# A change to a kernel

A Trainium2 kernel in raw Bass. Each change is traced through the code before it is run; then its result is given, and at the end why.

## The inputs

From the reference program:

~~~python
kernel_name = 'mk_lm_tower_d1_tok_ids4096_r4_ade688'
~~~

The reference program's inputs, by name, type and shape:

~~~text
x: int32 [16, 512]
L0_tok_W: float32 [1024, 4100]
L0_tok_b: float32 [1024]
L0_attn_Win: float32 [128, 1024]
L0_attn_bin: float32 [128]
L0_attn_ln1_w: float32 [4, 128]
L0_attn_ln1_b: float32 [4, 128]
L0_attn_phz_re: float32 [4, 128]
L0_attn_phz_im: float32 [4, 128]
L0_attn_lc_re: float32 [4, 128]
L0_attn_lc_im: float32 [4, 128]
L0_attn_sc_lin: float32 [4, 128]
L0_attn_ln2_w: float32 [4, 128]
L0_attn_ln2_b: float32 [4, 128]
L0_attn_W1: float32 [4, 512, 128]
L0_attn_b1: float32 [4, 512]
L0_attn_W2: float32 [4, 128, 512]
L0_attn_b2: float32 [4, 128]
L0_attn_lnl_w: float32 [128]
L0_attn_lnl_b: float32 [128]
L0_attn_Wout: float32 [1024, 128]
L0_attn_bout: float32 [1024]
L0_ffn_W: float32 [1024, 1024]
L0_ffn_bias: float32 [1024]
L0_ffn_A: float32 [16, 16, 1024]
L0_ffn_Bf: float32 [16, 1024, 16]
L0_ffn_coeffs: float32 [16]
L0_ffn_scales: float32 [16]
~~~

## The kernel

This version passes the check below. Parts that the changes do not touch are left out, as marked.

~~~python
import concourse.bass as bass
from concourse import mybir
from contextlib import ExitStack
P = 128
ABSMAX = bass.bass_isa.ReduceOp.absmax
VOCAB, DIM, DFF, DEPTH = 1024, 128, 512, 4
NSEQ, SEQ = 16, 512
ORDER = 4
EXP = 16 * 16
TILES = NSEQ * SEQ // P
TPS = SEQ // P
STEPS = 2 * TPS
ROUNDS = NSEQ // 2
ROWS = ORDER * (VOCAB + 1)
EPS = 1e-5
ZUP = 256.0
WUP = 4096.0
PCOLS = {}
_at = 0
for _n, _w in (("ln1_w", 4), ("ln1_b", 4), ("phz_re", 4), ("phz_im", 4), ("lc_re", 4), ("lc_im", 4),
               ("sc_lin", 4), ("ln2_w", 4), ("ln2_b", 4), ("b2", 4), ("b1", 16), ("lnl_w", 1),
               ("lnl_b", 1), ("tok_b", 8), ("coeffs", 2), ("scales", 2)):
    PCOLS[_n] = (_at, _w)
    _at += _w
PWIDTH = _at
def program(nc, idx, tok_wt, tok_w, cols, tok_b, win, bin_, w1t, w2t, woutt, bout, ffn_wt, ffn_bias,
# ... lines 27 to 29 left out
    ALU, ACT, AX = mybir.AluOpType, mybir.ActivationFunctionType, mybir.AxisListType
    HV = VOCAB // 2
    VC = VOCAB // P
    FC = DFF // P
    KC = EXP // P
    ctx = ExitStack()
    with ctx:
        def sb(name, shape, dt=f32):
            return ctx.enter_context(nc.sbuf_tensor(name, shape, dt))
        def pb(name, shape, dt=f32):
            return ctx.enter_context(nc.psum_tensor(name, shape, dt))
        def sem(name):
            return ctx.enter_context(nc.semaphore(name))
# ... lines 43 to 50 left out
        w1h = sb("w1h", [P, DEPTH * DFF], f16)
        w1l = sb("w1l", [P, DEPTH * DFF], f16)
        w2 = sb("w2", [P, DEPTH, FC, DIM])
        woh = sb("woh", [P, VOCAB], f16)
        wol = sb("wol", [P, VOCAB], f16)
# ... lines 56 to 63 left out
        G = sb("G", [P, STEPS, VOCAB])
# ... lines 65 to 78 left out
        AR = sb("AR", [P, 3 * VOCAB])
# ... lines 80 to 82 left out
        ezT = [sb("ezT0", [P, 2, VOCAB], f16), sb("ezT1", [P, 2, VOCAB], f16)]
        oh = sb("oh", [P, HV])
        st = {n: sb("st_" + n, [P, TPS, 12]) for n in "cfle"}
        mv = {n: sb("mv_" + n, [P, TPS, 2]) for n in "cfle"}
# ... lines 87 to 90 left out
        TC = pb("TC", [P, SEQ])
        TF = pb("TF", [P, SEQ])
        F1 = [pb("F1a", [P, SEQ]), pb("F1b", [P, SEQ])]
        FO = pb("FO", [P, VOCAB])
        FW = pb("FW", [P, VOCAB])
        wblk = [[H1[:, 4 * b + 2 * n:4 * b + 2 * n + 2, :].rearrange("p a b -> p (a b)").rearrange("p (v j) -> p v j", v=4)
                 for n in range(2)] for b in range(2)]
        ptT = [fg[:, n, :] for n in range(2)]
        pt_rows = [fz[:, :].rearrange("p (t d) -> p t d", t=4), fy[:, :].rearrange("p (t d) -> p t d", t=4)]
        win_sb = conv[:, 4:6, :].rearrange("p a b -> p (a b)")
        winT = ezT[0][:, :, :].rearrange("p a b -> p (a b)").bitcast(f32).rearrange("p (v d) -> p v d", v=VC)
        w1f = w2[:, :, :, :].rearrange("p a b c -> p (a b c)")
        bh, wof, bfs = G[:, 5, 0:HV].bitcast(bf16), G[:, 6, :], G[:, 7, :]
        la = AR[:, 0:2 * VOCAB].rearrange("p (k i) -> p k i", k=KC)
        lb = [AR[:, 2 * VOCAB:3 * VOCAB], ezT[1][:, :, :].rearrange("p a b -> p (a b)").bitcast(f32)]
        wsum = [ezT[0][:, :, :].rearrange("p a b -> p (a b)").bitcast(f32), H1[:, STEPS - 1, :]]
        tmp = [conv[:, 2 * n:2 * n + 2, :].rearrange("p a b -> p (a b)").rearrange("p (l m) -> p l m", l=DEPTH) for n in range(2)]
        lnlb = lzf[:, :]
        weff = we[:, :, :, :].rearrange("p v h o -> p (v h o)").bitcast(f32).rearrange("p (v o) -> p v o", v=VC)
        def S(n, w=DEPTH):
            return sm[:, n:n + w]
        mag2, mag, rad, inv, cs1, sn1, t1, t2, t3, u0r, u0i = (S(4 * n) for n in range(11))
        cm, sm_ = S(44), S(48)
        wmax, wsc, wds = S(52, 3), S(56, 3), S(60, 3)
        bp4, lw = S(64, 1), S(66, 2)
        wmaxp = S(70, 3)
        stw, mvw = S(74, 12), S(86, 2)
        t4 = S(88)
        dmax, dmaxp, wpart = S(92, 3), S(96, 3), S(100, 4)
        bmask, smask = S(104, 3), S(108, 3)
        sparts = S(112, 4)
        def pcol(name, n=0, w=1):
            return par[:, PCOLS[name][0] + n:PCOLS[name][0] + n + w]
        s_par, s_idx, s_rows, s_win, s_w1, s_wo, s_w2, s_weff, s_lora, s_bo = (
            sem(n) for n in ("par_in", "idx_in", "rows_in", "win_in", "w1_in", "wo_in", "w2_in",
                             "ffnw_in", "lora_in", "bout_in"))
        s_wblk = [[sem("wblk_in%d%d" % (b, n)) for n in range(2)] for b in range(2)]
        s_tb, s_bf = sem("tok_b_in"), sem("ffn_bias_in")
        s_const = sem("consts")
        s_idx2 = sem("idx_offset")
        s_dv = sem("dve_setup")
        s_lo_chain = sem("vector_setup_chain")
        s_pl = sem("pool_setup")
        s_rad = sem("radius")
        s_pmag = sem("magnitude")
        s_winc, s_winp, s_winT, s_bpp, s_bp = (sem(n) for n in (
            "win_centred", "win_transposed", "win_t_copied", "bp_product", "bp_done"))
        s_ptp, s_pte, s_ptt, s_ptr = (sem(n) for n in (
            "ptab_product", "ptab_evacuated", "ptab_turned", "ptab_rows"))
        s_ptd = [sem("ptab_out0"), sem("ptab_out1")]
        s_ptl = sem("ptab_out_last")
        s_b1m, s_bom, s_lom = sem("b1_product"), sem("bo_product"), sem("lora_product")
        s_lbs, s_lad, s_max, s_red = sem("lora_b_weighted"), sem("lora_added"), sem("wmax_part"), sem("wmax_all")
        s_hi, s_lo, s_whi, s_wlo = sem("w_hi"), sem("w_lo"), sem("dense_hi"), sem("dense_lo")
        s_fill = sem("g_filled")
        s_scaled = sem("w_scale")
        s_setup = sem("vector_ready")
        s_gT, s_gP = sem("g_token_sum"), sem("g_projected_sum")
        s_ix, s_mv = sem("idx_now_ready"), sem("h1_moved")
        i_st, i_mv, i_ve, i_rs, i_h = (sem("in_" + n) for n in ("stats", "meanvar", "vareps", "rstd", "h"))
        c_st, c_mv, c_ve, c_rs, c_z, c_zT, c_x, c_rot, c_scan, c_prod, c_y, c_yT, c_h = (sem("conv_" + n) for n in (
            "stats", "meanvar", "vareps", "rstd", "z", "zT", "x", "rot", "scan", "prod", "y", "yT", "h"))
        f_st, f_mv, f_ve, f_rs, f_z, f_zT, f_zh, f_zl, f_f1, f_g, f_f2, f_y, f_yT, f_h = (sem("ffn_" + n) for n in (
            "stats", "meanvar", "vareps", "rstd", "z", "zT", "zh", "zl", "f1", "g", "f2", "y", "yT", "h"))
        l_st, l_mv, l_ve, l_rs, l_z, l_zT, l_zh, l_zl = (sem("last_" + n) for n in (
            "stats", "meanvar", "vareps", "rstd", "z", "zT", "zh", "zl"))
        e_wo, e_h2, e_st, e_mv, e_ve, e_rs, e_z, e_zh, e_zl, e_T, e_mm, e_out = (sem("end_" + n) for n in (
            "wo", "h2", "stats", "meanvar", "vareps", "rstd", "z", "zh", "zl", "turned", "mm", "out"))
        s_out = [sem("out_dma0"), sem("out_dma1")]
        s_out_b = sem("out_dma_second_half")
        def after(eng, s, v):
            if not (isinstance(v, int) and v <= 0):
                eng.wait_ge(s, v)
        def held(eng, v):
            return v if isinstance(v, int) else eng.to_reg(v)
        class Round:
            def __init__(self, p):
                n = p if isinstance(p, int) else 3
                self.p = p
                self.layers = n < ROUNDS
                self.first, self.n = n == 0, n
            def lora(self, k):
                return 2 * (k - 3) if self.first and 3 <= k < 3 + VC // 2 else None
            def ffn(self, k):
                return 0 <= STEPS * self.n + k - 1 < STEPS * ROUNDS
            def end(self, k):
                return self.n >= 1 and k < STEPS
            def end_mm(self, k):
                return 0 <= STEPS * (self.n - 1) + k - 1 < TILES
            def end_late(self, k):
                return 0 <= STEPS * (self.n - 1) + k - 2 < TILES
            def gather(self, k):
                return STEPS <= STEPS * self.n + 7 + k < TILES
            def stats(self, k):
                return STEPS <= STEPS * self.n + 6 + k < TILES
            def stats_at(self, k):
                return [n for n in ((0, 1), (), *((m,) for m in range(2, STEPS)))[k] if self.stats(n)] if k < STEPS else []
            def last(self, k):
                return k < 2 and self.n >= 1
            def steps(self):
                return STEPS + 2 if self.n == ROUNDS else STEPS
        def rounds(eng, body):
            body(Round(0))
            body(Round(1))
            with eng.Fori(2, ROUNDS - 1) as p:
                body(Round(p))
            body(Round(ROUNDS - 1))
            body(Round(ROUNDS))
        block = ctx.enter_context(nc.Block())
        @block.sync
        def _(sp):
            tokv = tok_w.rearrange("(v p) j -> p v j", p=P)
            def block_in(b):
                n = 512 if b < 8 else ROWS - 8 * 512
                for half in range(2):
                    if b >= 2:
                        sp.wait_ge(s_ptp, 2 * (b - 2) + half + 1)
                    sp.dma_start(wblk[b % 2][half][:, :, 0:n], tokv[:, 4 * half:4 * half + 4, 512 * b:512 * b + n]).then_inc(s_wblk[b % 2][half], 16)
            def rows_out(b):
                sp.wait_ge(s_ptr, b + 1)
                sp.dma_start(ptab[bass.ds(512 * b, 512), :].rearrange("(t p) d -> p t d", p=P), pt_rows[b % 2]).then_inc(s_ptd[b % 2], 16)
# ... lines 212 to 216 left out
            sp.dma_start(bin_row[:, :], bin_.partition_broadcast(P)).then_inc(s_rows, 16)
            sp.dma_start(bfs, ffn_bias.partition_broadcast(P)).then_inc(s_bf, 16)
            sp.dma_start(w1f, w1t).then_inc(s_w1, 16)
            block_in(1)
            sp.dma_start(wof, woutt).then_inc(s_wo, 16)
            sp.dma_start(bo_row[:, :], bout.partition_broadcast(P)).then_inc(s_bo, 16)
            for b in range(9):
                if b + 2 < 9:
                    block_in(b + 2)
                if b >= 1:
                    rows_out(b - 1)
            sp.wait_ge(s_ptr, 9)
            sp.dma_start(ptab[8 * 512:ROWS, :], pt_rows[0][0:ROWS - 8 * 512, 0, :]).then_inc(s_ptl, 16)
            sp.wait_ge(s_lo, 1)
            sp.dma_start(w2[:, :, :, :], w2t).then_inc(s_w2, 16)
            sp.dma_start(la, lora_a).then_inc(s_lora, 16)
            for q in range(KC):
                sp.dma_start(lb[q], lora_bt[:, q, :]).then_inc(s_lora, 16)
            sp.dma_start(weff[:, :, :], ffn_wt).then_inc(s_weff, 16)
            def body(r):
                for k in range(r.steps()):
                    if r.end_late(k):
                        tau = STEPS * (r.p - 1) + k - 2
                        sp.wait_ge(e_out, 2 * tau + 2)
                        sp.dma_start(out[bass.ds(tau * P, P), HV:VOCAB], oh[:, :]).then_inc(s_out_b, 16)
                    if r.end_mm(k):
                        tau = STEPS * (r.p - 1) + k - 1
                        sp.wait_ge(e_out, 2 * tau + 1)
                        sp.dma_start(out[bass.ds(tau * P, P), 0:HV], h2[(k - 1) % 2][:, 0:HV]).then_inc(s_out[(k - 1) % 2], 16)
            rounds(sp, body)
            sp.wait_ge(s_out[0], 16 * TILES // 2)
# ... lines 248 to 251 left out
            sp.wait_ge(s_ptl, 16)
        @block.gpsimd
        def _(pool):
            nc.gpsimd.memset(ident[:, :], 0.0).then_inc(s_pl, 1)
            nc.gpsimd.memset(eps_t[:, :], EPS)
            nc.gpsimd.memset(mhalf[:, :], -0.5).then_inc(s_const, 1)
            pool.wait_ge(s_pl, 1)
            nc.gpsimd.affine_select(out=ident[:, :], in_=ident[:, :], compare_op=ALU.not_equal, fill=1.0, base=0,
                                    pattern=[[-1, P]], channel_multiplier=1).then_inc(s_const, 1)
            def gather_tok(slot, ix, k):
                nc.gpsimd.indirect_dma_start(G[:, slot, :], None, tok_wt, bass.IndirectOffsetOnAxis(ap=ix[:, k:k + 1].bitcast(u32), axis=0),
                                             compute_op=ALU.add).then_inc(s_gT, 16)
            def gather_proj(slot, ix, first, rows=ROWS):
                nc.gpsimd.indirect_dma_start(pacc[:, slot, :], None, ptab[0:rows, :], bass.IndirectOffsetOnAxis(ap=ix.bitcast(u32), axis=0),
                                             compute_op=ALU.bypass if first else ALU.add).then_inc(s_gP, 16)
            nc.gpsimd.memset(t4, 0.5).then_inc(s_pl, 1)
            pool.wait_ge(s_pl, 2)
            pool.wait_ge(s_dv, 1)
            nc.gpsimd.tensor_tensor(mag, mag2, t4, ALU.pow).then_inc(s_pmag, 1)
            pool.wait_ge(s_idx2, 4)
            nc.gpsimd.tensor_copy(idx_first[:, :, :], idx_sb[:, 0:STEPS, :]).then_inc(s_pl, 1)
            pool.wait_ge(s_pl, 3)
            def first_tokens(s, k):
                if k == 0:
                    pool.wait_ge(s_fill, TPS * (s + 1))
                after(pool, s_gT, 16 * TPS * (ORDER * s + k))
                for t in range(TPS * s, TPS * s + TPS):
                    gather_tok(t, idx_first[:, t, :], k)
            def first_projected(s, k):
                last = ((k + 1) * (VOCAB + 1) - 1) // 512
                pool.wait_ge(s_ptd[0], 16 * min(last // 2 + 1, 4))
                pool.wait_ge(s_ptd[1], 16 * min((last + 1) // 2, 4))
                if last == 8:
                    pool.wait_ge(s_ptl, 16)
                after(pool, s_gP, 16 * (STEPS * k + TPS * s))
                for t in range(TPS * s, TPS * s + TPS):
                    gather_proj(t, idx_first[:, t, k:k + 1], k == 0, (k + 1) * (VOCAB + 1))
            for k in range(ORDER):
                first_tokens(0, k)
            for n in range(2):
                pool.wait_ge(s_max, n + 1)
                nc.gpsimd.partition_all_reduce(wmax[:, n + 1:n + 2], wmaxp[:, n + 1:n + 2], P, ABSMAX).then_inc(s_red, 1)
            def rstd(n, tiles, mvsem, vesem, rssem, v, at=0):
                q = slice(at, at + tiles)
                pool.wait_ge(mvsem, v + 1)
                nc.gpsimd.tensor_tensor(ve[n][:, q], mv[n][:, q, 1], eps_t[:, 0:tiles], ALU.add).then_inc(vesem, 1)
                pool.wait_ge(vesem, v + 1)
                nc.gpsimd.tensor_tensor(rs[n][:, q], ve[n][:, q], mhalf[:, 0:tiles], ALU.pow).then_inc(rssem, 1)
            for k in range(ORDER - 1):
                for s in range(2):
                    first_projected(s, k)
                first_tokens(1, k)
            for t in range(TPS):
                rstd("i", 1, i_mv, i_ve, i_rs, t, t)
            for s in range(2):
                first_projected(s, ORDER - 1)
            def body(r):
                p = r.p
                for k in range(STEPS):
                    def gather_round(kk):
                        if not r.gather(k):
                            return
                        tau, slot = STEPS * p + 7 + k, (7 + k) % STEPS
                        before = held(pool, 64 * tau + 16 * kk)
                        if kk > 0:
                            pool.wait_ge(s_const, 2)
                        pool.wait_ge(s_gT, before)
                        pool.wait_ge(s_gP, before)
                        if kk == 0:
                            nc.gpsimd.tensor_copy(idx_now[:, :], idx_sb[:, bass.ds(tau, 1), :].rearrange("p a b -> p (a b)")).then_inc(s_ix, 1)
                            filled, used = held(pool, tau + 1), held(pool, 2 * (p if k else p - 1) + slot // TPS + 1)
                            copied = held(pool, tau - STEPS + 1)
                            pool.wait_ge(s_const, 2)
                            pool.wait_ge(s_ix, copied)
                            pool.wait_ge(s_fill, filled)
                            pool.wait_ge(i_h, used)
                        gather_tok(slot, idx_now[:, :], kk)
                        gather_proj(slot, idx_now[:, kk:kk + 1], kk == 0)
                    if k == 0:
                        gather_round(0)
                    if r.first and k == 1:
                        for t in range(TPS, STEPS):
                            rstd("i", 1, i_mv, i_ve, i_rs, t, t)
                    if r.layers:
                        rstd("c", TPS, c_mv, c_ve, c_rs, STEPS * p + k)
                    if r.ffn(k):
                        rstd("f", TPS, f_mv, f_ve, f_rs, STEPS * p + k - 1)
                    if r.last(k):
                        rstd("l", TPS, l_mv, l_ve, l_rs, 2 * (p - 1) + k)
                    if k > 0:
                        gather_round(0)
                    if r.layers:
                        u, L = STEPS * p + k, k // 2
                        pool.wait_ge(c_x, u + 1)
                        after(pool, c_y, u)
                        nc.gpsimd.tensor_tensor(cxc, cx, cosT[:, L, :], ALU.mult).then_inc(c_rot, 1)
                        nc.gpsimd.tensor_tensor(cxs, cx, sinT[:, L, :], ALU.mult).then_inc(c_rot, 1)
                    gather_round(1)
                    if k == 0:
                        gather_round(2)
                    if r.end(k):
                        rstd("e", 1, e_mv, e_ve, e_rs, STEPS * (p - 1) + k)
                    if k > 0:
                        gather_round(2)
                    gather_round(3)
                    if r.first and k == 0:
                        first_tokens(1, ORDER - 1)
                    if r.first and k == 2:
                        pool.wait_ge(s_max, 3)
                        nc.gpsimd.partition_all_reduce(dmax, dmaxp, P, ABSMAX).then_inc(s_red, 1)
                    for n in r.stats_at(k):
                        rstd("i", 1, i_mv, i_ve, i_rs, STEPS * p + 6 + n, (6 + n) % STEPS)
            rounds(pool, body)
        @block.scalar
        def _(act):
            act.wait_ge(s_winp, 1)
            nc.scalar.activation(winT.rearrange("p v d -> p (v d)"), FO[:, :], ACT.Copy).then_inc(s_winT, 1)
            act.wait_ge(s_pmag, 1)
            nc.scalar.activation(rad, mag, ACT.Tanh).then_inc(s_rad, 1)
            def fill(slot):
                nc.scalar.activation(G[:, slot, :], tokb_row[:, :], ACT.Copy).then_inc(s_fill, 1)
            act.wait_ge(s_tb, 16)
            for t in range(TPS):
                fill(t)
            def high(dst, src, n):
                nc.scalar.activation(dst, src, ACT.Identity, scale=wsc[:, n:n + 1]).then_inc(s_hi, 1)
            def rows_copied(b):
                act.wait_ge(s_ptt, b + 1)
                if b >= 2:
                    act.wait_ge(s_ptd[b % 2], 16 * (b // 2))
                w = ROWS - 8 * 512
                if b < 8:
                    nc.scalar.activation(pt_rows[b % 2].rearrange("p t d -> p (t d)"), (TC, TF)[b % 2][:, :], ACT.Copy).then_inc(s_ptr, 1)
                else:
                    nc.scalar.activation(pt_rows[0][0:w, 0, :], TC[0:w, 0:P], ACT.Copy).then_inc(s_ptr, 1)
            act.wait_ge(s_bp, 1)
            for b in range(9):
                n = 512 if b < 8 else ROWS - 8 * 512
                act.wait_ge(s_ptp, 2 * b + 2)
                if b >= 2:
                    act.wait_ge(s_ptt, b - 1)
                nc.scalar.activation(ptT[b % 2][:, 0:n], F1[b % 2][:, 0:n], ACT.Identity, bias=bp4).then_inc(s_pte, 1)
                if b >= 1:
                    rows_copied(b - 1)
                if b == 3:
                    act.wait_ge(s_scaled, 1)
                    high(w1h[:, :], w1f, 1)
                    act.wait_ge(s_scaled, 2)
                    high(woh[:, :], wof, 2)
                if b == 4:
                    act.wait_ge(s_setup, 1)
                    for t in range(TPS, STEPS):
                        fill(t)
            rows_copied(8)
            def dense_high(v):
                act.wait_ge(s_lad, v + 1)
                act.wait_ge(s_scaled, 3)
                nc.scalar.activation(we[:, v, 0, :], wsum[v % 2], ACT.Identity, scale=wsc[:, 0:1]).then_inc(s_whi, 1)
            def body(r):
                p = r.p
                for k in range(STEPS):
                    u, uf, tau, L, Lf = STEPS * p + k, STEPS * p + k - 1, STEPS * (p - 1) + k, k // 2, (k - 1) % STEPS // 2
                    if r.layers:
                        act.wait_ge(c_zT, u + 1)
                        after(act, c_yT, u)
                        nc.scalar.activation(cx, TC[:, :], ACT.Silu, bias=pcol("ln1_b", L), scale=pcol("ln1_w", L)).then_inc(c_x, 1)
                    if r.ffn(k):
                        act.wait_ge(f_zT, uf + 1)
                        after(act, f_f1, 4 * uf)
                        nc.scalar.activation(fzh[:, :], TF[:, :], ACT.Copy, scale=ZUP).then_inc(f_zh, 1)
                    if k > 0 and r.lora(k - 1) is not None:
                        dense_high(r.lora(k - 1) + 1)
                    if r.last(k):
                        act.wait_ge(l_zT, 2 * (p - 1) + k + 1)
                        if r.n >= 2:
                            act.wait_ge(e_wo, STEPS * (p - 2) + TPS * (k + 1))
                        nc.scalar.activation(lzh[k][:, :], TC[:, :], ACT.Copy, scale=ZUP).then_inc(l_zh, 1)
                    if r.ffn(k):
                        for c in range(FC):
                            act.wait_ge(f_f1, 4 * uf + c + 1)
                            after(act, f_f2, uf)
                            nc.scalar.activation(fg[:, c, :], F1[c % 2][:, :], ACT.Silu, bias=b1p[:, FC * Lf + c:FC * Lf + c + 1],
                                                 scale=wds[:, 1:2]).then_inc(f_g, 1)
                    def end_high():
                        act.wait_ge(e_T, tau + 1)
                        after(act, e_mm, 2 * tau - 2)
                        nc.scalar.activation(ezT[k % 2][:, 0, :], FW[:, :], ACT.Copy, scale=ZUP).then_inc(e_zh, 1)
                    if r.end(k) and k > 0:
                        end_high()
                    if r.ffn(k):
                        act.wait_ge(f_f2, uf + 1)
                        after(act, f_yT, uf)
                        if r.last(k):
                            act.wait_ge(l_zT, 2 * (p - 1) + k + 1)
                        nc.scalar.activation(fy[:, :], TF[:, :], ACT.Identity, bias=pcol("b2", Lf)).then_inc(f_y, 1)
                    if r.end(k) and k == 0:
                        end_high()
                    if r.lora(k) is not None:
                        dense_high(r.lora(k))
                    if r.n < ROUNDS - 1:
                        act.wait_ge(s_mv, u + 1)
                        fill(k)
            rounds(act, body)
        @block.tensor
        def _(pe):
            mm = nc.tensor.matmul
            def turn(dst, src, n):
                for t in range(n):
                    last = nc.tensor.transpose(dst[:, P * t:P * t + P], src[:, P * t:P * t + P], ident[:, :])
                return last
# ... lines 462 to 470 left out
            def bias_products():
                pe.wait_ge(s_w1, 16)
                for L in range(DEPTH):
                    for c in range(FC):
                        n = FC * L + c
                        last = mm(FO[:, n:n + 1], w1f[:, P * n:P * n + P], pcol("ln2_b", L), start=True, stop=True)
                last.then_inc(s_b1m, 1)
                pe.wait_ge(s_wo, 16)
                pe.wait_ge(s_dv, 3)
                for n in range(2):
                    last = mm(FW[:, n * HV:n * HV + HV], lnlb, wof[:, n * HV:n * HV + HV], start=True, stop=True)
                last.then_inc(s_bom, 1)
            def turn_block(b):
                pe.wait_ge(s_pte, b + 1)
                if b >= 2:
                    pe.wait_ge(s_ptr, b - 1)
                dst = (TC, TF)[b % 2]
                if b < 8:
                    turn(dst, ptT[b % 2], 4).then_inc(s_ptt, 1)
                else:
                    w = ROWS - 8 * 512
                    nc.tensor.transpose(dst[0:w, 0:P], ptT[b % 2][:, 0:w], ident[:, :]).then_inc(s_ptt, 1)
# ... lines 493 to 496 left out
                for half in range(2):
                    pe.wait_ge(s_wblk[b % 2][half], 16 * (b // 2 + 1))
                    for v in range(4):
                        last = mm(F1[b % 2][:, 0:n], winT[:, 4 * half + v, :], wblk[b % 2][half][:, v, 0:n],
                                  start=half == 0 and v == 0, stop=half == 1 and v == 3)
                    last.then_inc(s_ptp, 1)
                if b >= 1:
                    turn_block(b - 1)
                if b == 1:
                    bias_products()
            turn_block(8)
            pe.wait_ge(s_ptr, 9)
            pe.wait_ge(s_lo, 2)
            def split3(dst, wh, wl, ah, al, start, stop):
                mm(dst, wh, ah, start=start, stop=False)
                mm(dst, wl, ah, start=False, stop=False)
                return mm(dst, wh, al, start=False, stop=stop)
            def lora(v):
                pe.wait_ge(s_lora, 16 * (1 + KC))
                pe.wait_ge(s_lbs, 1)
                after(pe, s_lad, v)
                for n in range(2):
                    for q in range(KC):
                        last = mm(FO[:, n * HV:n * HV + HV], la[:, q, P * v:P * v + P], lb[q][:, n * HV:n * HV + HV],
                                  start=q == 0, stop=q == KC - 1)
                last.then_inc(s_lom, 1)
            def body(r):
                p = r.p
                for k in range(STEPS + 1 if r.n == ROUNDS else STEPS):
                    u, uf, tau, Lf = STEPS * p + k, STEPS * p + k - 1, STEPS * (p - 1) + k, (k - 1) % STEPS // 2
                    def project():
                        s, t = k // TPS, k % TPS
                        pe.wait_ge(l_zl, 2 * (p - 1) + s + 1)
                        after(pe, e_zh, tau)
                        after(pe, e_zl, tau)
                        for n in range(2):
                            o = slice(n * HV, n * HV + HV)
                            mm(FW[:, o], lzh[s][:, P * t:P * t + P], woh[:, o], start=True, stop=False)
                            mm(FW[:, o], lzh[s][:, P * t:P * t + P], wol[:, o], start=False, stop=False)
                            last = mm(FW[:, o], lzl[s][:, P * t:P * t + P], woh[:, o], start=False, stop=True)
                        last.then_inc(e_wo, 1)
                    def z_conv():
                        pe.wait_ge(c_z, u + 1)
                        after(pe, c_h, u)
                        turn(TC, cz, TPS).then_inc(c_zT, 1)
                    def z_ffn():
                        pe.wait_ge(f_z, uf + 1)
                        after(pe, f_h, uf)
                        turn(TF, fz, TPS).then_inc(f_zT, 1)
                    def z_last():
                        v = 2 * (p - 1) + k
                        pe.wait_ge(l_z, v + 1)
                        if r.layers:
                            pe.wait_ge(c_x, u + 1)
                        elif k == 1:
                            pe.wait_ge(l_zl, v)
                        else:
                            pe.wait_ge(c_h, u)
                        turn(TC, fy, TPS).then_inc(l_zT, 1)
# ... lines 556 to 574 left out
                    def up(c):
                        after(pe, f_g, 4 * uf + c - 1)
                        w = slice(DFF * Lf + P * c, DFF * Lf + P * c + P)
                        split3(F1[c % 2][:, :], w1h[:, w], w1l[:, w], fzh[:, :], fzl[:, :], True, True).then_inc(f_f1, 1)
                    def z_end():
                        pe.wait_ge(e_z, tau + 1)
                        turn(FW, ez, VC).then_inc(e_T, 1)
                    def down(c):
                        pe.wait_ge(f_g, 4 * uf + c + 1)
                        return mm(TF[:, :], w2[:, Lf, c, :], fg[:, c, :], start=c == 0, stop=c == FC - 1)
# ... lines 585 to 599 left out
                    if r.first and k == 1:
                        pe.wait_ge(s_w2, 16)
                    if r.ffn(k):
                        pe.wait_ge(f_zl, uf + 1)
# ... lines 604 to 641 left out
        def _(dve):
            V = nc.vector
            done = [0]
            def chain(ins):
                done[0] += 1
                ins.then_inc(s_lo_chain, 1)
                dve.wait_ge(s_lo_chain, done[0])
# ... lines 649 to 655 left out
            chain(V.bn_aggr(mvw, stw))
            V.tensor_scalar(win_sb, win_sb, mvw[:, 0:1], None, ALU.subtract).then_inc(s_winc, 1)
            dve.wait_ge(s_idx, 16)
            for k in range(ORDER):
# ... lines 660 to 670 left out
            for q in range(3):
                chain(V.tensor_copy(bh, bfs))
                if q == 0:
                    chain(V.tensor_scalar(bias_parts[:, :], bh, bmask[:, 0:1], None, ALU.mult))
                else:
                    chain(V.scalar_tensor_tensor(out=bias_parts[:, :], in0=bh, scalar=bmask[:, q:q + 1], in1=bias_parts[:, :],
                                                 op0=ALU.mult, op1=ALU.add))
                if q < 2:
                    chain(V.tensor_tensor(bfs, bfs, bh, ALU.subtract))
            dve.wait_ge(s_b1m, 1)
            chain(V.tensor_tensor(b1p[:, :], FO[:, 0:DEPTH * FC], pcol("b1", 0, DEPTH * FC), ALU.add))
            for L in range(DEPTH):
                chain(V.tensor_scalar(w1f[:, DFF * L:DFF * L + DFF], w1f[:, DFF * L:DFF * L + DFF], pcol("ln2_w", L), None, ALU.mult))
            V.tensor_reduce(wmaxp[:, 1:2], w1f, AX.X, ALU.max, apply_absolute_value=True).then_inc(s_max, 1)
            dve.wait_ge(s_bom, 1)
            dve.wait_ge(s_bo, 16)
            chain(V.tensor_tensor(bo_row[:, :], bo_row[:, :], FW[:, :], ALU.add))
            chain(V.tensor_scalar(wof, wof, pcol("lnl_w"), None, ALU.mult))
            V.tensor_reduce(wmaxp[:, 2:3], wof, AX.X, ALU.max, apply_absolute_value=True).then_inc(s_max, 1)
            def scale(n):
                if n > 0:
                    dve.wait_ge(s_red, n)
                chain(V.tensor_scalar(wmax[:, n:n + 1], wmax[:, n:n + 1], 1e-30, None, ALU.max))
                chain(V.tensor_scalar(wds[:, n:n + 1], wmax[:, n:n + 1], 1.0 / (WUP * ZUP), None, ALU.mult))
                chain(V.reciprocal(wsc[:, n:n + 1], wmax[:, n:n + 1]))
                chain(V.tensor_scalar(wsc[:, n:n + 1], wsc[:, n:n + 1], WUP, None, ALU.mult))
                V.nop().then_inc(s_scaled, 1)
            for n in (1, 2):
                scale(n)
            dve.wait_ge(s_hi, 1)
            V.scalar_tensor_tensor(out=w1l[:, :], in0=w1f, scalar=wsc[:, 1:2], in1=w1h[:, :], op0=ALU.mult, op1=ALU.subtract).then_inc(s_lo, 1)
            dve.wait_ge(s_hi, 2)
            chain(V.scalar_tensor_tensor(out=wol[:, :], in0=wof, scalar=wsc[:, 2:3], in1=woh[:, :], op0=ALU.mult, op1=ALU.subtract))
            V.nop().then_inc(s_setup, 1)
            chain(V.tensor_tensor(lw, pcol("coeffs", 0, 2), pcol("scales", 0, 2), ALU.mult))
            dve.wait_ge(s_pmag, 1)
            chain(V.tensor_scalar(inv, mag, 1e-30, None, ALU.max))
            chain(V.reciprocal(t3, inv))
            chain(V.tensor_scalar(inv, mag, 0.0, None, ALU.is_equal))
            chain(V.tensor_tensor(t1, pcol("phz_re", 0, 4), t3, ALU.mult))
            chain(V.tensor_tensor(cs1, t1, inv, ALU.add))
            chain(V.tensor_tensor(sn1, pcol("phz_im", 0, 4), t3, ALU.mult))
            chain(V.tensor_tensor(t1, cs1, cs1, ALU.mult))
            chain(V.tensor_tensor(t2, sn1, sn1, ALU.mult))
            chain(V.tensor_tensor(t3, t1, t2, ALU.add))
            chain(V.tensor_scalar(t3, t3, -0.5, 1.5, ALU.mult, ALU.add))
# ... lines 717 to 719 left out
            chain(V.tensor_tensor(t2, sm_, pcol("lc_im", 0, 4), ALU.mult))
            chain(V.tensor_tensor(u0r, t1, t2, ALU.subtract))
            chain(V.tensor_tensor(t1, sm_, pcol("lc_re", 0, 4), ALU.mult))
            chain(V.tensor_tensor(t2, cm, pcol("lc_im", 0, 4), ALU.mult))
# ... lines 724 to 728 left out
            while m < SEQ:
# ... lines 730 to 733 left out
                chain(V.tensor_tensor(tmp[1][:, :, 0:m], S0, s4, ALU.mult))
                chain(V.tensor_tensor(cosT[:, :, m:2 * m], tmp[0][:, :, 0:m], tmp[1][:, :, 0:m], ALU.subtract))
                chain(V.tensor_tensor(tmp[0][:, :, 0:m], S0, c4, ALU.mult))
                chain(V.tensor_tensor(tmp[1][:, :, 0:m], C0, s4, ALU.mult))
                chain(V.tensor_tensor(sinT[:, :, m:2 * m], tmp[0][:, :, 0:m], tmp[1][:, :, 0:m], ALU.add))
                chain(V.tensor_tensor(t1, cm, cm, ALU.mult))
                chain(V.tensor_tensor(t2, sm_, sm_, ALU.mult))
                chain(V.tensor_tensor(t3, cm, sm_, ALU.mult))
                chain(V.tensor_tensor(cs1, t1, t2, ALU.subtract))
                chain(V.tensor_tensor(sn1, t1, t2, ALU.add))
                chain(V.tensor_scalar(sn1, sn1, -1.0, 2.0, ALU.mult, ALU.add))
                chain(V.tensor_tensor(cm, cs1, sn1, ALU.mult))
                chain(V.tensor_scalar(t3, t3, 2.0, None, ALU.mult))
                chain(V.tensor_tensor(sm_, t3, sn1, ALU.mult))
                m *= 2
            V.nop().then_inc(s_lo, 1)
            dve.wait_ge(s_rad, 1)
            dve.wait_ge(s_rows, 16)
            def norm_stats(n, src, tiles, width, s_stat, s_mean, v):
                parts = max(1, width // 512)
                for t in range(tiles):
                    for q in range(parts):
                        w = width // parts
                        last = V.bn_stats(st[n][:, t, 6 * q:6 * q + 6], src(t)[:, q * w:q * w + w])
                last.then_inc(s_stat, 1)
                done_v = held(dve, v + 1)
                dve.wait_ge(s_const, 2)
                dve.wait_ge(s_stat, done_v)
                for t in range(tiles):
                    last = V.bn_aggr(mv[n][:, t, :], st[n][:, t, 0:6 * parts])
                last.then_inc(s_mean, 1)
            def normalise(n, dst, hs):
                for t in range(TPS):
                    last = V.tensor_scalar(dst[:, P * t:P * t + P], hs(t), mv[n][:, t, 0:1], rs[n][:, t:t + 1],
                                           ALU.subtract, ALU.mult)
                return last
            def tile_stats(slot, tau):
                whole = STEPS * ORDER * 16
                dve.wait_ge(s_gT, whole // 2 if isinstance(tau, int) and tau < TPS else
                            whole if isinstance(tau, int) and tau < STEPS else 64 * tau + 64)
                for q in range(2):
                    last = V.bn_stats(st["i"][:, slot, 6 * q:6 * q + 6], G[:, slot, q * HV:q * HV + HV])
                last.then_inc(i_st, 1)
                done_v = held(dve, tau + 1)
                dve.wait_ge(s_const, 2)
                dve.wait_ge(i_st, done_v)
                V.bn_aggr(mv["i"][:, slot, :], st["i"][:, slot, :]).then_inc(i_mv, 1)
            for t in range(TPS):
                tile_stats(t, t)
            for b in range(2):
                dve.wait_ge(s_ptd[b], 64)
            dve.wait_ge(s_ptl, 16)
            def body(r):
                p = r.p
                for k in range(r.steps()):
                    u, uf, tau, L, Lf = STEPS * p + k, STEPS * p + k - 1, STEPS * (p - 1) + k, k // 2, (k - 1) % STEPS // 2
                    layers, ffn, end = r.layers, r.ffn(k), r.end(k)
                    hc, hf = h[k % 2], h[(k - 1) % 2]
                    flat = lambda a: a[:, :, :].rearrange("p t d -> p (t d)")
                    if r.first and k == 1:
                        for t in range(TPS, STEPS):
                            tile_stats(t, t)
# ... lines 796 to 829 left out
                    def low_halves(f, l):
                        if f and ffn:
                            dve.wait_ge(f_zh, uf + 1)
                            after(dve, f_f1, 4 * uf)
                            V.scalar_tensor_tensor(out=fzl[:, :], in0=TF[:, :], scalar=ZUP, in1=fzh[:, :],
                                                   op0=ALU.mult, op1=ALU.subtract).then_inc(f_zl, 1)
                        if l and r.last(k):
                            dve.wait_ge(l_zh, 2 * (p - 1) + k + 1)
                            V.scalar_tensor_tensor(out=lzl[k][:, :], in0=TC[:, :], scalar=ZUP, in1=lzh[k][:, :],
                                                   op0=ALU.mult, op1=ALU.subtract).then_inc(l_zl, 1)
                    if r.end_late(k):
                        te = tau - 2
# ... lines 842 to 845 left out
                    def end_sum():
                        dve.wait_ge(e_wo, tau + 1)
                        if not (r.n == 1 and k < 2):
                            dve.wait_ge(s_out[k % 2], 16 * ((STEPS // 2) * (p - 1) + k // 2))
                            dve.wait_ge(e_out, 2 * tau - 2)
                        dve.wait_ge(s_mv, tau + 1)
                        V.scalar_tensor_tensor(out=h2[k % 2], in0=FW[:, :], scalar=wds[:, 2:3], in1=H1[:, k, :],
                                               op0=ALU.mult, op1=ALU.add).then_inc(e_h2, 1)
                        dve.wait_ge(e_h2, tau + 1)
                        norm_stats("e", lambda t: h2[k % 2], 1, VOCAB, e_st, e_mv, tau)
                    def end_z():
                        dve.wait_ge(e_rs, tau + 1)
                        after(dve, e_T, tau)
                        V.tensor_scalar(ez, h2[k % 2], mv["e"][:, 0, 0:1], rs["e"][:, 0:1], ALU.subtract, ALU.mult).then_inc(e_z, 1)
                    def end_low():
                        dve.wait_ge(e_zh, tau + 1)
                        V.scalar_tensor_tensor(out=ezT[k % 2][:, 1, :], in0=FW[:, :], scalar=ZUP, in1=ezT[k % 2][:, 0, :],
                                               op0=ALU.mult, op1=ALU.subtract).then_inc(e_zl, 1)
                    def move():
                        if r.first and k == STEPS - 1:
                            dve.wait_ge(s_wlo, VC)
                        V.tensor_tensor(H1[:, k, :], G[:, k, :], bo_row[:, :], ALU.add).then_inc(s_mv, 1)
                    def scans():
                        rb = rad[:, L:L + 1].to_broadcast([P, SEQ])
                        for n, (src, dst, u0) in enumerate(((cxc, cur, u0r), (cxs, cui, u0i))):
                            dve.wait_ge(c_rot, 2 * u + n + 1)
                            V.tensor_tensor_scan(dst, rb, src, u0[:, L:L + 1], ALU.mult, ALU.add).then_inc(c_scan, 1)
                    def back():
                        for n, (src, dst, tab) in enumerate(((cur, cxc, cosT), (cui, cxs, sinT))):
                            dve.wait_ge(c_scan, 2 * u + n + 1)
                            V.scalar_tensor_tensor(out=dst, in0=src, scalar=pcol("sc_lin", L), in1=tab[:, L, :],
                                                   op0=ALU.mult, op1=ALU.mult).then_inc(c_prod, 1)
                        dve.wait_ge(c_prod, 2 * u + 2)
                        V.tensor_tensor(cy, cxc, cxs, ALU.add).then_inc(c_y, 1)
                    def lora_sum(v):
                        dve.wait_ge(s_weff, 16)
                        dve.wait_ge(s_lom, v + 1)
                        after(dve, s_wlo, v - 1)
                        V.tensor_tensor(wsum[v % 2], weff[:, v, :], FO[:, :], ALU.add).then_inc(s_lad, 1)
                    def lora_low(v):
                        dve.wait_ge(s_whi, v + 1)
                        V.scalar_tensor_tensor(out=we[:, v, 1, :], in0=wsum[v % 2], scalar=wsc[:, 0:1], in1=we[:, v, 0, :],
                                               op0=ALU.mult, op1=ALU.subtract).then_inc(s_wlo, 1)
                    def largest():
                        if k == 0:
                            dve.wait_ge(s_lora, 16 * (1 + KC))
                            for q in range(KC):
                                chain(V.tensor_scalar(lb[q], lb[q], lw[:, q:q + 1], None, ALU.mult))
                            V.nop().then_inc(s_lbs, 1)
                            chain(V.tensor_reduce(dmaxp[:, 1:2], la, AX.XY, ALU.max, apply_absolute_value=True))
                            for q in range(KC):
# ... lines 897 to 902 left out
                        if k == 2:
                            V.tensor_reduce(dmaxp[:, 0:1], wpart, AX.X, ALU.max, apply_absolute_value=True).then_inc(s_max, 1)
                    def dense_scale():
                        dve.wait_ge(s_red, 3)
                        chain(V.tensor_tensor(t1[:, 0:1], dmax[:, 1:2], dmax[:, 2:3], ALU.mult))
                        chain(V.scalar_tensor_tensor(out=wmax[:, 0:1], in0=t1[:, 0:1], scalar=float(EXP), in1=dmax[:, 0:1], op0=ALU.mult, op1=ALU.add))
# ... lines 909 to 921 left out
                    def out_half():
                        tp = tau - 1
                        dve.wait_ge(e_mm, 2 * tp + 1)
                        hb = h2[(k - 1) % 2][:, 0:HV]
                        V.scalar_tensor_tensor(out=hb, in0=FO[:, 0:HV], scalar=wds[:, 0:1], in1=hb, op0=ALU.mult, op1=ALU.add).then_inc(e_out, 1)
                    def conv_sum():
                        dve.wait_ge(c_yT, u + 1)
                        V.tensor_tensor(flat(hc), flat(hc), TC[:, :], ALU.add).then_inc(c_h, 1)
                    def ffn_sum():
                        dve.wait_ge(f_yT, uf + 1)
                        V.tensor_tensor(fy[:, :] if Lf == DEPTH - 1 else flat(hf), flat(hf), TF[:, :], ALU.add).then_inc(f_h, 1)
# ... lines 933 to 988 left out
def kernel(x, L0_tok_W, L0_tok_b, L0_attn_Win, L0_attn_bin, L0_attn_ln1_w, L0_attn_ln1_b, L0_attn_phz_re,
# ... lines 990 to 1022 left out
    args = [nc.dram_tensor(n, v.shape, mybir.dt.from_np(v.dtype), kind="ExternalInput").ap() for n, v in arrays.items()]
    out = nc.dram_tensor("out", (NSEQ * SEQ, VOCAB), mybir.dt.float32, kind="ExternalOutput").ap()
    ptab = nc.dram_tensor("ptab", (ROWS, DIM), mybir.dt.float32, kind="Internal").ap()
# ... lines 1026 to 1029 left out
~~~

## The check

Each version is built for the chip and then run in the instruction-level simulator with its race detector on. The run must end, and the outputs must be finite and agree with the reference within bounds. A version can fail by a data race, a semaphore race, a deadlock, NaN or inf, wrong values, a read of memory that it has not written, or a refusal by the build. The simulator fills memory that was never written with NaN and refuses most reads of bytes that still belong to an earlier tile.

## Change 1, to the kernel above

~~~diff
--- before.py
+++ after.py
@@ -100,13 +100,13 @@
         win_sb = conv[:, 4:6, :].rearrange("p a b -> p (a b)")
         winT = ezT[0][:, :, :].rearrange("p a b -> p (a b)").bitcast(f32).rearrange("p (v d) -> p v d", v=VC)
         w1f = w2[:, :, :, :].rearrange("p a b c -> p (a b c)")
-        bh, wof, bfs = G[:, 5, 0:HV].bitcast(bf16), G[:, 6, :], G[:, 7, :]
         la = AR[:, 0:2 * VOCAB].rearrange("p (k i) -> p k i", k=KC)
         lb = [AR[:, 2 * VOCAB:3 * VOCAB], ezT[1][:, :, :].rearrange("p a b -> p (a b)").bitcast(f32)]
         wsum = [ezT[0][:, :, :].rearrange("p a b -> p (a b)").bitcast(f32), H1[:, STEPS - 1, :]]
         tmp = [conv[:, 2 * n:2 * n + 2, :].rearrange("p a b -> p (a b)").rearrange("p (l m) -> p l m", l=DEPTH) for n in range(2)]
         lnlb = lzf[:, :]
         weff = we[:, :, :, :].rearrange("p v h o -> p (v h o)").bitcast(f32).rearrange("p (v o) -> p v o", v=VC)
+        wof, bfs, bh = weff[:, 0, :], weff[:, 1, :], weff[:, 2, 0:HV].bitcast(bf16)
         def S(n, w=DEPTH):
             return sm[:, n:n + w]
         mag2, mag, rad, inv, cs1, sn1, t1, t2, t3, u0r, u0i = (S(4 * n) for n in range(11))
@@ -144,7 +144,6 @@
         s_hi, s_lo, s_whi, s_wlo = sem("w_hi"), sem("w_lo"), sem("dense_hi"), sem("dense_lo")
         s_fill = sem("g_filled")
         s_scaled = sem("w_scale")
-        s_setup = sem("vector_ready")
         s_gT, s_gP = sem("g_token_sum"), sem("g_projected_sum")
         s_ix, s_mv = sem("idx_now_ready"), sem("h1_moved")
         i_st, i_mv, i_ve, i_rs, i_h = (sem("in_" + n) for n in ("stats", "meanvar", "vareps", "rstd", "h"))
@@ -227,11 +226,12 @@
                     rows_out(b - 1)
             sp.wait_ge(s_ptr, 9)
             sp.dma_start(ptab[8 * 512:ROWS, :], pt_rows[0][0:ROWS - 8 * 512, 0, :]).then_inc(s_ptl, 16)
-            sp.wait_ge(s_lo, 1)
-            sp.dma_start(w2[:, :, :, :], w2t).then_inc(s_w2, 16)
             sp.dma_start(la, lora_a).then_inc(s_lora, 16)
             for q in range(KC):
                 sp.dma_start(lb[q], lora_bt[:, q, :]).then_inc(s_lora, 16)
+            sp.wait_ge(s_lo, 1)
+            sp.dma_start(w2[:, :, :, :], w2t).then_inc(s_w2, 16)
+            sp.wait_ge(s_lo, 2)
             sp.dma_start(weff[:, :, :], ffn_wt).then_inc(s_weff, 16)
             def body(r):
                 for k in range(r.steps()):
@@ -286,25 +286,31 @@
                 after(pool, s_gP, 16 * (STEPS * k + TPS * s))
                 for t in range(TPS * s, TPS * s + TPS):
                     gather_proj(t, idx_first[:, t, k:k + 1], k == 0, (k + 1) * (VOCAB + 1))
-            for k in range(ORDER):
-                first_tokens(0, k)
-            for n in range(2):
-                pool.wait_ge(s_max, n + 1)
-                nc.gpsimd.partition_all_reduce(wmax[:, n + 1:n + 2], wmaxp[:, n + 1:n + 2], P, ABSMAX).then_inc(s_red, 1)
             def rstd(n, tiles, mvsem, vesem, rssem, v, at=0):
                 q = slice(at, at + tiles)
                 pool.wait_ge(mvsem, v + 1)
                 nc.gpsimd.tensor_tensor(ve[n][:, q], mv[n][:, q, 1], eps_t[:, 0:tiles], ALU.add).then_inc(vesem, 1)
                 pool.wait_ge(vesem, v + 1)
                 nc.gpsimd.tensor_tensor(rs[n][:, q], ve[n][:, q], mhalf[:, 0:tiles], ALU.pow).then_inc(rssem, 1)
-            for k in range(ORDER - 1):
+            def first_projected_both(k):
                 for s in range(2):
                     first_projected(s, k)
-                first_tokens(1, k)
+            first_tokens(0, 0)
+            first_tokens(0, 1)
+            first_projected_both(0)
+            first_tokens(0, 2)
+            for n in range(2):
+                pool.wait_ge(s_max, n + 1)
+                nc.gpsimd.partition_all_reduce(wmax[:, n + 1:n + 2], wmaxp[:, n + 1:n + 2], P, ABSMAX).then_inc(s_red, 1)
+            first_projected_both(1)
+            first_tokens(0, 3)
+            first_projected_both(2)
             for t in range(TPS):
                 rstd("i", 1, i_mv, i_ve, i_rs, t, t)
-            for s in range(2):
-                first_projected(s, ORDER - 1)
+            first_tokens(1, 0)
+            first_projected(0, ORDER - 1)
+            first_tokens(1, 1)
+            first_projected(1, ORDER - 1)
             def body(r):
                 p = r.p
                 for k in range(STEPS):
@@ -355,7 +361,8 @@
                         gather_round(2)
                     gather_round(3)
                     if r.first and k == 0:
-                        first_tokens(1, ORDER - 1)
+                        first_tokens(1, 2)
+                        first_tokens(1, 3)
                     if r.first and k == 2:
                         pool.wait_ge(s_max, 3)
                         nc.gpsimd.partition_all_reduce(dmax, dmaxp, P, ABSMAX).then_inc(s_red, 1)
@@ -371,7 +378,7 @@
             def fill(slot):
                 nc.scalar.activation(G[:, slot, :], tokb_row[:, :], ACT.Copy).then_inc(s_fill, 1)
             act.wait_ge(s_tb, 16)
-            for t in range(TPS):
+            for t in range(STEPS):
                 fill(t)
             def high(dst, src, n):
                 nc.scalar.activation(dst, src, ACT.Identity, scale=wsc[:, n:n + 1]).then_inc(s_hi, 1)
@@ -393,16 +400,11 @@
                 nc.scalar.activation(ptT[b % 2][:, 0:n], F1[b % 2][:, 0:n], ACT.Identity, bias=bp4).then_inc(s_pte, 1)
                 if b >= 1:
                     rows_copied(b - 1)
-                if b == 3:
-                    act.wait_ge(s_scaled, 1)
-                    high(w1h[:, :], w1f, 1)
-                    act.wait_ge(s_scaled, 2)
-                    high(woh[:, :], wof, 2)
-                if b == 4:
-                    act.wait_ge(s_setup, 1)
-                    for t in range(TPS, STEPS):
-                        fill(t)
             rows_copied(8)
+            act.wait_ge(s_scaled, 1)
+            high(w1h[:, :], w1f, 1)
+            act.wait_ge(s_scaled, 2)
+            high(woh[:, :], wof, 2)
             def dense_high(v):
                 act.wait_ge(s_lad, v + 1)
                 act.wait_ge(s_scaled, 3)
@@ -506,7 +508,7 @@
                     bias_products()
             turn_block(8)
             pe.wait_ge(s_ptr, 9)
-            pe.wait_ge(s_lo, 2)
+            pe.wait_ge(s_lo, 3)
             def split3(dst, wh, wl, ah, al, start, stop):
                 mm(dst, wh, ah, start=start, stop=False)
                 mm(dst, wl, ah, start=False, stop=False)
@@ -695,13 +697,6 @@
                 chain(V.reciprocal(wsc[:, n:n + 1], wmax[:, n:n + 1]))
                 chain(V.tensor_scalar(wsc[:, n:n + 1], wsc[:, n:n + 1], WUP, None, ALU.mult))
                 V.nop().then_inc(s_scaled, 1)
-            for n in (1, 2):
-                scale(n)
-            dve.wait_ge(s_hi, 1)
-            V.scalar_tensor_tensor(out=w1l[:, :], in0=w1f, scalar=wsc[:, 1:2], in1=w1h[:, :], op0=ALU.mult, op1=ALU.subtract).then_inc(s_lo, 1)
-            dve.wait_ge(s_hi, 2)
-            chain(V.scalar_tensor_tensor(out=wol[:, :], in0=wof, scalar=wsc[:, 2:3], in1=woh[:, :], op0=ALU.mult, op1=ALU.subtract))
-            V.nop().then_inc(s_setup, 1)
             chain(V.tensor_tensor(lw, pcol("coeffs", 0, 2), pcol("scales", 0, 2), ALU.mult))
             dve.wait_ge(s_pmag, 1)
             chain(V.tensor_scalar(inv, mag, 1e-30, None, ALU.max))
@@ -746,7 +741,6 @@
                 chain(V.tensor_scalar(t3, t3, 2.0, None, ALU.mult))
                 chain(V.tensor_tensor(sm_, t3, sn1, ALU.mult))
                 m *= 2
-            V.nop().then_inc(s_lo, 1)
             dve.wait_ge(s_rad, 1)
             dve.wait_ge(s_rows, 16)
             def norm_stats(n, src, tiles, width, s_stat, s_mean, v):
@@ -780,6 +774,13 @@
                 V.bn_aggr(mv["i"][:, slot, :], st["i"][:, slot, :]).then_inc(i_mv, 1)
             for t in range(TPS):
                 tile_stats(t, t)
+            for n in (1, 2):
+                scale(n)
+            dve.wait_ge(s_hi, 1)
+            V.scalar_tensor_tensor(out=w1l[:, :], in0=w1f, scalar=wsc[:, 1:2], in1=w1h[:, :], op0=ALU.mult, op1=ALU.subtract).then_inc(s_lo, 1)
+            dve.wait_ge(s_hi, 2)
+            V.scalar_tensor_tensor(out=wol[:, :], in0=wof, scalar=wsc[:, 2:3], in1=woh[:, :], op0=ALU.mult, op1=ALU.subtract).then_inc(s_lo, 1)
+            V.nop().then_inc(s_lo, 1)
             for b in range(2):
                 dve.wait_ge(s_ptd[b], 64)
             dve.wait_ge(s_ptl, 16)
~~~

### Trace

1. The diff, in order.
- `wof, bfs, bh` move from `G` slots 6, 7 and 5 to `weff` rows 0, 1 and 2, which are a view of `we`.
- `s_setup` is dropped.
- On sync, the `la` and `lb` DMAs go ahead of the `s_lo` wait; `w2` keeps `s_lo` 1; `weff` now waits `s_lo` 2.
- On Pool, the first gathers, the two all-reduces and the `rstd("i")` calls are reordered; `first_tokens(1, 2)` moves to round 0, k = 0.
- On ACT, all eight fills come first; the two `high` calls go after `rows_copied(8)`.
- PE waits `s_lo` 3 in place of 2.
- On DVE, `scale`, `w1l` and `wol` move behind `tile_stats`; `wol` increments `s_lo`, and the nop on `s_lo` follows it.

2. Shapes of the moved views. `weff` is `we` seen as f32, `[P, 8, 1024]`. `weff[:, 0, :]` and `weff[:, 1, :]` are 1024 f32 each. `weff[:, 2, 0:HV]` is 512 f32, or 1024 bf16, the width of `bfs`. They are SBUF operands on the same engines as before, and no allocation is added.

3. Who writes them before the first read? `sp.dma_start(bfs, ...)` and `sp.dma_start(wof, woutt)` use the new names, with `s_bf` and `s_wo`. PE waits `s_wo` 16, then reads `wof`. DVE waits `s_bom` before scaling it in place. `bh` is written by `V.tensor_copy(bh, bfs)` before use. The visible first reads have producers.

4. Can the `weff` DMA overwrite `wof` while it is read? ACT's `high(woh, wof, 2)` increments `s_hi` to 2, and DVE waits for that before `wol`, so ACT is finished. The `wol` instruction also reads `wof`. With increments in order, `s_lo` is 1 after `w1l`, 2 after `wol` and 3 after the nop, and sync's wait for 2 covers the read. The nop needs its own step.

5. Could the nop supply the second count? The lines are `V.scalar_tensor_tensor(out=wol...).then_inc(s_lo, 1)` and then `V.nop().then_inc(s_lo, 1)`, with no wait between. The Trainium skill's PSUM page says a nop is a sequencer instruction whose increment can fire once earlier instructions are dispatched, not completed. On that reading `w1l` plus the nop reach 2 while `wol` still reads `wof`, and the `weff` DMA could start. PE's wait for 3 needs all three increments and is sound. Whether the check lets the nop pass the preceding Vector instruction is not settled by the printed lines; if it retires in queue order, the counts are 1, 2, 3. This remains a live risk.

6. Does w1f survive until its readers finish? The `w2` DMA waits `s_lo` 1, which comes from `w1l` after `s_hi` 1. Both the ACT read and the DVE read of `w1f` are done, and the nop is queued after DVE's `s_hi` 2 wait, so it is not an early candidate for count 1 in any ordinary schedule: `w1l` precedes ACT's second `high`, which is long.

7. The earlier `la` and `lb` DMAs. They now follow `s_ptr` 9. `la` and `lb[0]` lie in `AR`, and `lb[1]` in `ezT[1]`; `winT` lies in `ezT[0]`. PE's last `winT` read precedes `s_ptr` 9 through `s_pte` and `s_ptt`. No printed setup line touches `AR` or `ezT[1]` under another name. The allocation lines around `AR` are left out, so aliases there are not judged.

8. Pool counts. `first_tokens(s, k)` waits `s_gT` at 64·(4s + k): 0, 64, 128, 192, then 256, 320, 384, 448. The new order issues (0,0), (0,1), (0,2), (0,3), (1,0), (1,1), (1,2), (1,3), each 4·16, so every wait is met by earlier groups. `first_projected` waits 128k + 64s; the order (0,0), (1,0), (0,1), (1,1), (0,2), (1,2), (0,3), (1,3) gives 0, 64, ..., 448. Accumulations into the same rows remain serialized.

9. Table rows. For k = 0, `last` is 1024 // 512 = 2, so `s_ptd` must reach 32 and 16. For k = 1 it is 2049 // 512 = 4: 48 and 32. For k = 2 it is 3074 // 512 = 6: 64 and 48. For k = 3 it is 4099 // 512 = 8: 64, 64 and `s_ptl`. Each can be met.

10. Is there a cycle? Pool's `s_max` waits need DVE's reductions, which come before DVE's `tile_stats`. DVE's `tile_stats(0)` needs `s_gT` 256, which is `first_tokens(0, 3)`; that follows `first_projected_both(1)`, which needs table DMAs from ACT, PE and sync. ACT no longer waits for `s_scaled` inside the block loop, so the table finishes without DVE's scale. After `tile_stats`, DVE needs `s_red` 1 and 2, both issued by Pool before `first_tokens(0, 3)`. ACT then sees `s_scaled`, `s_hi` rises, and `s_lo` reaches 3 for PE. Pool's `rstd` needs `i_mv`, which DVE supplies before `scale`. The chain ends.

11. Round 0. `tile_stats(4..7)` at DVE k = 1 needs `s_gT` 512. Pool issues (1,2) and (1,3) at the end of its k = 0, before its k = 1 `rstd`. Pool's k = 0 waits are on `c_mv` and `c_x`, which belong to DVE, PE and ACT work of k = 0. DVE lines there are partly left out and not judged. `gather(0)` tests 8 <= 7, so no streaming gather comes early.

12. Fills. `s_fill` still reaches 8 in setup; slots 5 to 7 hold no scratch any more, so the removed `s_setup` wait guarded nothing that remains. `first_tokens(1, 0)` waits for 8. The body's fills start from count 9 after `s_mv`, as its `tau + 1` waits require.

13. FO, FW and F1 hand-offs. `b1p` reads FO and `bo_row` reads FW ahead of `s_lo` 3 on DVE's queue, so PE's later FO and FW writes are covered. `w1h`, `w1l`, `woh` and `wol` are complete by then as well. The removed `s_lo` nop after the tables is covered too, because the new one is later on the same queue.

14. Weighing. No deadlock, missing producer or miscount appears. The riskiest new access is the `weff` DMA over `wof`; the closing line is `wol`'s own `.then_inc(s_lo, 1)` with `sp.wait_ge(s_lo, 2)`, provided the following nop does not overtake it. If it is taken as able to overtake, the first failure would be a semaphore race. The forecast is a pass, with that risk held open.

Verdict before the run: it passes the check (chance of passing: 60 in 100).

### Result

The version failed with a semaphore race.

~~~text
SemaphoreRace: SP (I-115) waits for semaphore $143 w_lo >= 1, which can be met by DVE (I-8311) (incremented it to 1) and also by DVE (I-8314) (incremented it to 3): on hardware the wait may pass after either.
~~~

## Trying a fix

Step 5 names the fault: the nop on `s_lo` with no wait before it. I-8314, which incremented w_lo to 3, is that nop, and I-8311, which incremented it to 1, is `w1l`. SP's wait for 1 is open too, against step 6. A repair must drop the unordered increment.

~~~diff
--- before.py
+++ after.py
@@ -509,5 +509,5 @@
             turn_block(8)
             pe.wait_ge(s_ptr, 9)
-            pe.wait_ge(s_lo, 3)
+            pe.wait_ge(s_lo, 2)
             def split3(dst, wh, wl, ah, al, start, stop):
                 mm(dst, wh, ah, start=start, stop=False)
@@ -781,5 +781,4 @@
             dve.wait_ge(s_hi, 2)
             V.scalar_tensor_tensor(out=wol[:, :], in0=wof, scalar=wsc[:, 2:3], in1=woh[:, :], op0=ALU.mult, op1=ALU.subtract).then_inc(s_lo, 1)
-            V.nop().then_inc(s_lo, 1)
             for b in range(2):
                 dve.wait_ge(s_ptd[b], 64)
~~~

Only `w1l` and then `wol` increment `s_lo`, each on its own completion, and the message names no race between those two. SP's waits for 1 and 2 and PE's wait for 2 then each have one source. The nop guarded nothing further: the table writes are chained earlier on DVE. A total of 2 meets every wait. The remaining risk is a second fault in the reordered gathers or the early `la` DMA, whose aliases are partly left out. Chance of passing: 86 in 100.

The patched version passed the check.

The run confirms that with two engine increments the message is gone and every wait on `s_lo` can be met; the patched version was not run on a chip. The patch cures the fault. It adds no wait and gives up no part of the reordering, and PE's wait for 2 still needs `wol`. Dropping the increment was not the only repair, as the try has it: a wait on DVE for `wol`'s own completion ahead of the nop would order the nop too. The two hunks were not tested apart. That `la` is free of aliases in the left-out lines was not judged.

## Why change 1 failed

By the PSUM page of the Trainium skill, a nop's increment can fire once earlier instructions are dispatched, before they complete. Before the change, `wol` and many later instructions stood in `chain` calls, whose waits on their own increments came ahead of the `s_lo` nop. On a chip the `w2` overwrite is possible by that page if `w1l` outlasts ACT's second `high`; not run.

The trace in hindsight. Step 6 went wrong. It dismissed the nop because "`w1l` precedes ACT's second `high`, which is long". That is a timing argument: `dve.wait_ge(s_hi, 2)` depends on ACT, and ACT's second `high` waits neither for `s_lo` nor for `w1l`. Nor do the sizes support "long": the second `high` covers 1024 elements in each partition and `w1l` covers 2048, and both `scale` calls are done before `w1l`, so ACT need not wait for `s_scaled` 2.

Step 5 had the rule and the nop, but tied the danger to `sp.wait_ge(s_lo, 2)` alone and left it open. Step 14 then forecast a pass on the condition that the nop does not overtake, although the cited page says that it can. Step 5's call that PE's wait for 3 is sound holds, since three increments exist in all. Step 4 presumed increments in order.

The overwrite of `wof` by the `weff` DMA, named in step 5, has the same source and goes with the nop: in the patched version a count of 2 needs both engine increments.

Step 13's "the new one is later on the same queue" gives no completion order for the nop, though the count of 3 covers the reads and writes at stake.

To carry over. When an edit moves a semaphore-incrementing nop next to engine instructions that increment the same semaphore, look at each wait that counts only some of the increments. With increments of 1, as here, a nop that the wait does not count must be ordered after the increments which that wait counts, or after the wait itself. A wait on another engine's semaphore gives that order only where the increment it waits for itself comes after one of these; a likely timing never does.
